# A change to a kernel

A Trainium2 kernel in Tile for eight cores. Each change is traced through the code before it is run; then its result is given, and at the end why.

## The inputs

From the reference program:

~~~python
kernel_name = 'mk_rec_standalone_d1_rec_r8_47feda'
_drawn_inputs = setup_float32
def setup_float32(seed: int=0):
    np.random.seed(seed)
    _w = jnp.asarray
    def _rec_inputs():
        import jax
        import jax.numpy as jnp
        _rk = jax.random.key(0)
        r_x = jax.random.bernoulli(jax.random.fold_in(_rk, 1), 0.0003262, (512, 12288)).astype(jnp.float32)
        return r_x
    r_x = _rec_inputs()
    def _L0_rec_setup():
        import jax, jax.numpy as jnp
        import numpy as np
        B = 256
        IN_DIM = 12288
        H1 = 256
        H2 = 32
        key = jax.random.key(0)
        ks = jax.random.split(key, 7)
        x = (jax.random.uniform(ks[0], (B, IN_DIM), dtype=jnp.float32) < 32.0 / IN_DIM).astype(jnp.float32)
        s1 = 1.0 / np.sqrt(IN_DIM)
        s2 = 1.0 / np.sqrt(H1)
        s3 = 1.0 / np.sqrt(H2)
        return {'x': x, 'W1': jax.random.normal(ks[1], (H1, IN_DIM), dtype=jnp.float32) * s1, 'b1': jax.random.normal(ks[2], (H1,), dtype=jnp.float32) * s1, 'W2': jax.random.normal(ks[3], (H2, H1), dtype=jnp.float32) * s2, 'b2': jax.random.normal(ks[4], (H2,), dtype=jnp.float32) * s2, 'Wout': jax.random.normal(ks[5], (1, H2), dtype=jnp.float32) * s3, 'bout': jax.random.normal(ks[6], (1,), dtype=jnp.float32) * s3}
    _L0_rec_all = _L0_rec_setup()
    _L0_rec_in = {k: v for k, v in _L0_rec_all.items() if k in ('W1', 'b1', 'W2', 'b2', 'Wout', 'bout')}
    del _L0_rec_all
    return {'r_x': r_x, 'L0_rec_W1': _L0_rec_in['W1'], 'L0_rec_b1': _L0_rec_in['b1'], 'L0_rec_W2': _L0_rec_in['W2'], 'L0_rec_b2': _L0_rec_in['b2'], 'L0_rec_Wout': _L0_rec_in['Wout'], 'L0_rec_bout': _L0_rec_in['bout']}
def setup_float32(seed=0):
    import zlib
    import numpy as np
    out = dict(_drawn_inputs(seed))
    spreads = {}
    factors = {'L0_rec_b1': 4.287}
    for name, (base, spread) in spreads.items():
        noise = np.random.default_rng([zlib.crc32(name.encode()), seed]).standard_normal(out[name].shape)
        drawn = base * np.exp(spread * noise) if base else spread * noise
        out[name] = jnp.asarray(drawn.astype(out[name].dtype))
    for name, factor in factors.items():
        out[name] = (out[name] * factor).astype(out[name].dtype)
    return out
def setup_inputs():
    return {k: jnp.asarray(v).astype(jnp.bfloat16) for k, v in setup_float32(0).items()}
~~~

## The kernel

This version passes the check below.

~~~python
from concourse import mybir
import concourse.bass as bass
BF = mybir.dt.bfloat16
F32 = mybir.dt.float32
ACT = mybir.ActivationFunctionType
ALU = mybir.AluOpType
AXL = ("core_a", "core_b", "hbm")
G = [list(range(8))]
def input_shard_spec():
    return {"r_x": (None, AXL), "L0_rec_W1": (None, AXL)}
def kernel(tc, ins, outs):
    nc = tc.nc
    x, w1 = ins["r_x"], ins["L0_rec_W1"]
    b1, w2, b2 = ins["L0_rec_b1"], ins["L0_rec_W2"], ins["L0_rec_b2"]
    wo, bo = ins["L0_rec_Wout"], ins["L0_rec_bout"]
    out = outs[0]
    KS = x.shape[1]
    KG = KS // 4
    NC = KG // 64
    with tc.sbuf_pool(name="sb", bufs=1) as sb, tc.psum_pool(name="mp", bufs=1) as mp, tc.psum_pool(name="ap", bufs=2) as ap:
        ident = sb.tile([128, 128], BF, name="ident")
        nc.gpsimd.memset(ident[:], 1.0)
        nc.gpsimd.affine_select(out=ident[:], in_=ident[:], compare_op=ALU.is_equal,
                                fill=0.0, base=0, pattern=[[-1, 128]], channel_multiplier=1)
        wn = [sb.tile([128, 4, KG], BF, name=f"wn{i}") for i in range(2)]
        xn = [sb.tile([128, 4, KG], BF, name=f"xn{i}") for i in range(4)]
        eng = [nc.sync, nc.scalar, nc.gpsimd]
        cnt = [0]
        def load(dst, src):
            for g in range(4):
                e = eng[cnt[0] % 3]
                cnt[0] += 1
                e.dma_start(out=dst[32 * g:32 * (g + 1), :, :],
                            in_=src[:, KG * g:KG * (g + 1)].rearrange("(q j) k -> j q k", j=32))
        load(wn[0], w1[0:128, :])
        load(xn[0], x[0:128, :])
        load(wn[1], w1[128:256, :])
        for i in range(1, 4):
            load(xn[i], x[128 * i:128 * (i + 1), :])
        w2s = sb.tile([32, 256], BF, name="w2s")
        nc.scalar.dma_start(out=w2s[:], in_=w2[:, :])
        b1b = sb.tile([128, 2], BF, name="b1b")
        nc.sync.dma_start(out=b1b[:], in_=b1[:].rearrange("(h p) -> p h", p=128))
        b2b = sb.tile([32, 1], BF, name="b2b")
        nc.scalar.dma_start(out=b2b[:], in_=b2[:].unsqueeze(1))
        wob = sb.tile([32, 1], BF, name="wob")
        nc.sync.dma_start(out=wob[:], in_=wo[:, :].rearrange("a p -> p a"))
        bob = sb.tile([1, 1], BF, name="bob")
        nc.scalar.dma_start(out=bob[:], in_=bo[:].unsqueeze(1))
        b1f = sb.tile([128, 2], F32, name="b1f")
        b2f = sb.tile([32, 1], F32, name="b2f")
        bof = sb.tile([1, 1], F32, name="bof")
        nc.gpsimd.tensor_copy(b1f[:], b1b[:])
        nc.gpsimd.tensor_copy(b2f[:], b2b[:])
        nc.gpsimd.tensor_copy(bof[:], bob[:])
        wt = [sb.tile([128, NC, 4, 32], F32, name=f"wt{i}") for i in range(2)]
        xt = [sb.tile([128, NC, 4, 32], F32, name=f"xt{i}") for i in range(4)]
        def transp(dst, src, parts=2):
            s = src[:].bitcast(F32).rearrange("p q (c i) -> p q c i", i=32)
            d = dst[:].rearrange("p c q j -> p q c j")
            st = NC // parts
            for c in range(0, NC, st):
                nc.vector.transpose(d[:, :, c:c + st, :], s[:, :, c:c + st, :])
        def view(t):
            return t[:].rearrange("p c q j -> p c (q j)").bitcast(BF).rearrange("p c (r e) -> p c r e", e=2)
        send = sb.tile([128, 8, 2, 64], BF, name="send")
        accs = {}
        def mm(b, h):
            if b not in accs:
                accs[b] = ap.tile([128, 2, 128], F32, name="acc")
            a, wv, xv = accs[b][:, h, :], view(wt[h]), view(xt[b])
            n = 0
            for c in range(NC):
                for e in range(2):
                    nc.tensor.matmul(a, wv[:, c, :, e], xv[:, c, :, e], start=(n == 0), stop=(n == 2 * NC - 1))
                    n += 1
            nc.scalar.copy(send[:, 2 * b:2 * b + 2, h, :], a.rearrange("p (s c) -> p s c", s=2))
        transp(wt[0], wn[0])
        transp(xt[0], xn[0])
        mm(0, 0)
        transp(wt[1], wn[1])
        mm(0, 1)
        for b in range(1, 4):
            transp(xt[b], xn[b])
            mm(b, 0)
            mm(b, 1)
        recv = sb.tile([128, 8, 128], BF, name="recv")
        with tc.collective(replica_groups=G, shared_outs=[recv[:]], sems=1) as cc:
            (s0,) = cc.sems
            inc = cc.remote_dma_broadcast_einops(recv[:], send[:].rearrange("p r h c -> p r (h c)"), remote_sem=s0,
                                                 rearrange="R p S c -> S p R c")
            cc.wait_inc(s0, inc, acquire=[recv[:]])
        w2t = sb.tile([128, 2, 32], BF, name="w2t")
        p2 = mp.tile([128, 2, 32], BF, name="p2")
        for h in range(2):
            nc.tensor.transpose(p2[:, h, :], w2s[:, 128 * h:128 * (h + 1)], ident[0:32, 0:32])
        nc.scalar.copy(w2t[:], p2[:])
        hs = mp.tile([128, 128], F32, name="hs")
        for r in range(8):
            nc.tensor.matmul(hs[:], ident[:], recv[:, r, :], start=(r == 0), stop=(r == 7))
        h1a = sb.tile([128, 64], BF, name="h1a")
        h1b = sb.tile([128, 64], BF, name="h1b")
        nc.vector.tensor_scalar(h1a[:], hs[:, 0:64], b1f[:, 0:1], 0.0, op0=ALU.add, op1=ALU.max)
        nc.scalar.activation(h1b[:], hs[:, 64:128], ACT.Relu, bias=b1f[:, 1:2])
        p3 = mp.tile([32, 64], F32, name="p3")
        nc.tensor.matmul(p3[:], w2t[:, 0, :], h1a[:], start=True, stop=False)
        nc.tensor.matmul(p3[:], w2t[:, 1, :], h1b[:], start=False, stop=True)
        h2 = sb.tile([32, 64], BF, name="h2")
        nc.vector.tensor_scalar(h2[:], p3[:], b2f[:], 0.0, op0=ALU.add, op1=ALU.max)
        p4 = mp.tile([1, 64], F32, name="p4")
        nc.tensor.matmul(p4[:], wob[:], h2[:], start=True, stop=True)
        y = sb.tile([1, 64], BF, name="y")
        nc.vector.tensor_scalar(y[:], p4[:], bof[:], None, op0=ALU.add)
        yall = sb.tile([1, 8, 64], BF, name="yall")
        with tc.collective(replica_groups=G, shared_outs=[yall[:]], sems=1) as cc:
            (s0,) = cc.sems
            inc = cc.remote_dma_broadcast_einops(yall[:], y[:], remote_sem=s0, repeat="R p f -> S p R f")
            cc.wait_inc(s0, inc, acquire=[yall[:]])
        nc.sync.dma_start(out=out[:, :].rearrange("(o n) c -> o (n c)", o=1), in_=yall[:].rearrange("p r f -> p (r f)"))
~~~

## The check

Each version is built for the chip and then run in the instruction-level simulator with its race detector on. The run must end, and the outputs must be finite and agree with the reference within bounds. A version can fail by a data race, a semaphore race, a deadlock, NaN or inf, wrong values, a read of memory that it has not written, or a refusal by the build. The simulator fills memory that was never written with NaN and refuses most reads of bytes that still belong to an earlier tile. Tile gives a tile its slot at its first write; tiles of one tag take their slots in the order in which the code first writes them, while other ready work may be reordered; a deadlock over slots is found when the kernel is built.

## Change 1, to the kernel above

~~~diff
--- before.py
+++ after.py
@@ -6,6 +6,8 @@
 ALU = mybir.AluOpType
 AXL = ("core_a", "core_b", "hbm")
 G = [list(range(8))]
+CH = [64, 128, 128, 128, 64]
+N_WARM = 10
 def input_shard_spec():
     return {"r_x": (None, AXL), "L0_rec_W1": (None, AXL)}
 def kernel(tc, ins, outs):
@@ -17,46 +19,53 @@
     KS = x.shape[1]
     KG = KS // 4
     NC = KG // 64
-    with tc.sbuf_pool(name="sb", bufs=1) as sb, tc.psum_pool(name="mp", bufs=1) as mp, tc.psum_pool(name="ap", bufs=2) as ap:
+    with tc.sbuf_pool(name="sb", bufs=1) as sb, tc.psum_pool(name="tp", bufs=2) as tp, \
+            tc.psum_pool(name="mp", bufs=1) as mp, tc.psum_pool(name="ap", bufs=3) as ap, tc.manual_schedule():
+        wn = sb.tile([128, 4, KG], BF, name="wn")
+        wb = sb.tile([128, KS], BF, name="wb")
+        xn = [sb.tile([128, n // 32, KG], BF, name=f"xn{i}") for i, n in enumerate(CH)]
+        def ld(e, dst, src, g):
+            e.dma_start(out=dst[32 * g:32 * (g + 1), :, :],
+                        in_=src[:, KG * g:KG * (g + 1)].rearrange("(q j) k -> j q k", j=32))
+        offs = [sum(CH[:i]) for i in range(len(CH))]
+        xsrc = [x[o:o + n, :] for o, n in zip(offs, CH)]
+        S, A, P = nc.sync, nc.scalar, nc.gpsimd
+        wa_src = w1[0:128, :]
+        ld(S, wn, wa_src, 0)
+        ld(A, wn, wa_src, 1)
+        ld(P, wn, wa_src, 2)
+        ld(S, wn, wa_src, 3)
+        A.dma_start(out=wb[:], in_=w1[128:256, :])
+        for i in range(len(CH)):
+            ld(P, xn[i], xsrc[i], 0)
+            ld(S, xn[i], xsrc[i], 1)
+            ld(A, xn[i], xsrc[i], 2)
+            ld((S, P)[i % 2], xn[i], xsrc[i], 3)
+        w2s = sb.tile([32, 256], BF, name="w2s")
+        S.dma_start(out=w2s[:], in_=w2[:, :])
+        b1b = sb.tile([128, 2], BF, name="b1b")
+        S.dma_start(out=b1b[:], in_=b1[:].rearrange("(h p) -> p h", p=128))
+        b2b = sb.tile([32, 1], BF, name="b2b")
+        S.dma_start(out=b2b[:], in_=b2[:].unsqueeze(1))
+        wob = sb.tile([32, 1], BF, name="wob")
+        S.dma_start(out=wob[:], in_=wo[:, :].rearrange("a p -> p a"))
+        bob = sb.tile([1, 1], BF, name="bob")
+        S.dma_start(out=bob[:], in_=bo[:].unsqueeze(1))
+        zer = sb.tile([128, 512], BF, name="zer")
+        nc.vector.memset(zer[:], 0.0)
+        warm = sb.tile([1, 1], F32, name="warm")
+        nc.scalar.copy(warm[:], zer[0:1, 0:1])
         ident = sb.tile([128, 128], BF, name="ident")
         nc.gpsimd.memset(ident[:], 1.0)
         nc.gpsimd.affine_select(out=ident[:], in_=ident[:], compare_op=ALU.is_equal,
                                 fill=0.0, base=0, pattern=[[-1, 128]], channel_multiplier=1)
-        wn = [sb.tile([128, 4, KG], BF, name=f"wn{i}") for i in range(2)]
-        xn = [sb.tile([128, 4, KG], BF, name=f"xn{i}") for i in range(4)]
-        eng = [nc.sync, nc.scalar, nc.gpsimd]
-        cnt = [0]
-        def load(dst, src):
-            for g in range(4):
-                e = eng[cnt[0] % 3]
-                cnt[0] += 1
-                e.dma_start(out=dst[32 * g:32 * (g + 1), :, :],
-                            in_=src[:, KG * g:KG * (g + 1)].rearrange("(q j) k -> j q k", j=32))
-        load(wn[0], w1[0:128, :])
-        load(xn[0], x[0:128, :])
-        load(wn[1], w1[128:256, :])
-        for i in range(1, 4):
-            load(xn[i], x[128 * i:128 * (i + 1), :])
-        w2s = sb.tile([32, 256], BF, name="w2s")
-        nc.scalar.dma_start(out=w2s[:], in_=w2[:, :])
-        b1b = sb.tile([128, 2], BF, name="b1b")
-        nc.sync.dma_start(out=b1b[:], in_=b1[:].rearrange("(h p) -> p h", p=128))
-        b2b = sb.tile([32, 1], BF, name="b2b")
-        nc.scalar.dma_start(out=b2b[:], in_=b2[:].unsqueeze(1))
-        wob = sb.tile([32, 1], BF, name="wob")
-        nc.sync.dma_start(out=wob[:], in_=wo[:, :].rearrange("a p -> p a"))
-        bob = sb.tile([1, 1], BF, name="bob")
-        nc.scalar.dma_start(out=bob[:], in_=bo[:].unsqueeze(1))
-        b1f = sb.tile([128, 2], F32, name="b1f")
-        b2f = sb.tile([32, 1], F32, name="b2f")
-        bof = sb.tile([1, 1], F32, name="bof")
-        nc.gpsimd.tensor_copy(b1f[:], b1b[:])
-        nc.gpsimd.tensor_copy(b2f[:], b2b[:])
-        nc.gpsimd.tensor_copy(bof[:], bob[:])
-        wt = [sb.tile([128, NC, 4, 32], F32, name=f"wt{i}") for i in range(2)]
-        xt = [sb.tile([128, NC, 4, 32], F32, name=f"xt{i}") for i in range(4)]
-        def transp(dst, src, parts=2):
-            s = src[:].bitcast(F32).rearrange("p q (c i) -> p q c i", i=32)
+        hs = mp.tile([128, 512], F32, name="hs")
+        for i in range(N_WARM):
+            nc.tensor.matmul(hs[:], zer[:, 0:128], zer[:], start=True, stop=True)
+        wt = [sb.tile([128, NC, 4, 32], F32, name="wt0"), sb.tile([128, NC, 4, 32], F32, name="wt1")]
+        xt = [sb.tile([128, NC, n // 32, 32], F32, name=f"xt{i}") for i, n in enumerate(CH)]
+        def transp(dst, src, parts):
+            s = src[:].bitcast(F32).rearrange("p q (i c) -> p q c i", i=32)
             d = dst[:].rearrange("p c q j -> p q c j")
             st = NC // parts
             for c in range(0, NC, st):
@@ -64,56 +73,61 @@
         def view(t):
             return t[:].rearrange("p c q j -> p c (q j)").bitcast(BF).rearrange("p c (r e) -> p c r e", e=2)
         send = sb.tile([128, 8, 2, 64], BF, name="send")
-        accs = {}
-        def mm(b, h):
-            if b not in accs:
-                accs[b] = ap.tile([128, 2, 128], F32, name="acc")
-            a, wv, xv = accs[b][:, h, :], view(wt[h]), view(xt[b])
-            n = 0
-            for c in range(NC):
+        transp(wt[0], wn, 2)
+        wbv = wb[:].rearrange("p (m c e) -> p c e m", e=2, c=NC)
+        w1v = view(wt[1])
+        for c in range(0, NC, 3):
+            p = tp.tile([128, 3, 2, 128], BF, name="tps")
+            for j in range(3):
                 for e in range(2):
-                    nc.tensor.matmul(a, wv[:, c, :, e], xv[:, c, :, e], start=(n == 0), stop=(n == 2 * NC - 1))
-                    n += 1
-            nc.scalar.copy(send[:, 2 * b:2 * b + 2, h, :], a.rearrange("p (s c) -> p s c", s=2))
-        transp(wt[0], wn[0])
-        transp(xt[0], xn[0])
-        mm(0, 0)
-        transp(wt[1], wn[1])
-        mm(0, 1)
-        for b in range(1, 4):
-            transp(xt[b], xn[b])
-            mm(b, 0)
-            mm(b, 1)
+                    nc.tensor.transpose(p[:, j, e, :], wbv[:, c + j, e, :], ident[:])
+            nc.scalar.copy(w1v[:, c:c + 3, :, :].rearrange("p c r e -> p c e r"), p[:])
+        for i, n in enumerate(CH):
+            transp(xt[i], xn[i], 2)
+            a = ap.tile([128, 2, 128], F32, name="acc")
+            xv = view(xt[i])
+            o = offs[i]
+            for h in range(2):
+                wv = view(wt[h])
+                m = 0
+                for c in range(NC):
+                    for e in range(2):
+                        nc.tensor.matmul(a[:, h, 0:n], wv[:, c, :, e], xv[:, c, :, e], start=(m == 0), stop=(m == 2 * NC - 1))
+                        m += 1
+                nc.scalar.copy(send[:, o // 64:(o + n) // 64, h, :], a[:, h, 0:n].rearrange("p (s c) -> p s c", c=64))
         recv = sb.tile([128, 8, 128], BF, name="recv")
-        with tc.collective(replica_groups=G, shared_outs=[recv[:]], sems=1) as cc:
-            (s0,) = cc.sems
+        yall = sb.tile([1, 8, 64], BF, name="yall")
+        b1f = sb.tile([128, 2], F32, name="b1f")
+        b2f = sb.tile([32, 1], F32, name="b2f")
+        bof = sb.tile([1, 1], F32, name="bof")
+        nc.gpsimd.tensor_copy(b1f[:], b1b[:])
+        nc.gpsimd.tensor_copy(b2f[:], b2b[:])
+        nc.gpsimd.tensor_copy(bof[:], bob[:])
+        with tc.collective(replica_groups=G, shared_outs=[recv[:], yall[:]], sems=2) as cc:
+            s0, s1 = cc.sems
             inc = cc.remote_dma_broadcast_einops(recv[:], send[:].rearrange("p r h c -> p r (h c)"), remote_sem=s0,
                                                  rearrange="R p S c -> S p R c")
             cc.wait_inc(s0, inc, acquire=[recv[:]])
-        w2t = sb.tile([128, 2, 32], BF, name="w2t")
-        p2 = mp.tile([128, 2, 32], BF, name="p2")
-        for h in range(2):
-            nc.tensor.transpose(p2[:, h, :], w2s[:, 128 * h:128 * (h + 1)], ident[0:32, 0:32])
-        nc.scalar.copy(w2t[:], p2[:])
-        hs = mp.tile([128, 128], F32, name="hs")
-        for r in range(8):
-            nc.tensor.matmul(hs[:], ident[:], recv[:, r, :], start=(r == 0), stop=(r == 7))
-        h1a = sb.tile([128, 64], BF, name="h1a")
-        h1b = sb.tile([128, 64], BF, name="h1b")
-        nc.vector.tensor_scalar(h1a[:], hs[:, 0:64], b1f[:, 0:1], 0.0, op0=ALU.add, op1=ALU.max)
-        nc.scalar.activation(h1b[:], hs[:, 64:128], ACT.Relu, bias=b1f[:, 1:2])
-        p3 = mp.tile([32, 64], F32, name="p3")
-        nc.tensor.matmul(p3[:], w2t[:, 0, :], h1a[:], start=True, stop=False)
-        nc.tensor.matmul(p3[:], w2t[:, 1, :], h1b[:], start=False, stop=True)
-        h2 = sb.tile([32, 64], BF, name="h2")
-        nc.vector.tensor_scalar(h2[:], p3[:], b2f[:], 0.0, op0=ALU.add, op1=ALU.max)
-        p4 = mp.tile([1, 64], F32, name="p4")
-        nc.tensor.matmul(p4[:], wob[:], h2[:], start=True, stop=True)
-        y = sb.tile([1, 64], BF, name="y")
-        nc.vector.tensor_scalar(y[:], p4[:], bof[:], None, op0=ALU.add)
-        yall = sb.tile([1, 8, 64], BF, name="yall")
-        with tc.collective(replica_groups=G, shared_outs=[yall[:]], sems=1) as cc:
-            (s0,) = cc.sems
-            inc = cc.remote_dma_broadcast_einops(yall[:], y[:], remote_sem=s0, repeat="R p f -> S p R f")
-            cc.wait_inc(s0, inc, acquire=[yall[:]])
+            w2t = sb.tile([128, 2, 32], BF, name="w2t")
+            p2 = tp.tile([128, 2, 32], BF, name="tps")
+            for h in range(2):
+                nc.tensor.transpose(p2[:, h, :], w2s[:, 128 * h:128 * (h + 1)], ident[0:32, 0:32])
+            nc.scalar.copy(w2t[:], p2[:])
+            for r in range(8):
+                nc.tensor.matmul(hs[:, 0:128], ident[:], recv[:, r, :], start=(r == 0), stop=(r == 7))
+            h1a = sb.tile([128, 64], BF, name="h1a")
+            h1b = sb.tile([128, 64], BF, name="h1b")
+            nc.vector.tensor_scalar(h1a[:], hs[:, 0:64], b1f[:, 0:1], 0.0, op0=ALU.add, op1=ALU.max)
+            nc.scalar.activation(h1b[:], hs[:, 64:128], ACT.Relu, bias=b1f[:, 1:2])
+            p3 = mp.tile([32, 64], F32, name="p3")
+            nc.tensor.matmul(p3[:], w2t[:, 0, :], h1a[:], start=True, stop=False)
+            nc.tensor.matmul(p3[:], w2t[:, 1, :], h1b[:], start=False, stop=True)
+            h2 = sb.tile([32, 64], BF, name="h2")
+            nc.vector.tensor_scalar(h2[:], p3[:], b2f[:], 0.0, op0=ALU.add, op1=ALU.max)
+            p4 = mp.tile([1, 64], F32, name="p4")
+            nc.tensor.matmul(p4[:], wob[:], h2[:], start=True, stop=True)
+            y = sb.tile([1, 64], BF, name="y")
+            nc.vector.tensor_scalar(y[:], p4[:], bof[:], None, op0=ALU.add)
+            inc = cc.remote_dma_broadcast_einops(yall[:], y[:], remote_sem=s1, repeat="R p f -> S p R f")
+            cc.wait_inc(s1, inc, acquire=[yall[:]])
         nc.sync.dma_start(out=out[:, :].rearrange("(o n) c -> o (n c)", o=1), in_=yall[:].rearrange("p r f -> p (r f)"))
~~~

### Trace

1. Hunks in the diff's order.
 - Constants: `CH` = 64, 128, 128, 128, 64 and `N_WARM` = 10.
 - Pools: `tp` (2), `mp` (1) and `ap` (3) in PSUM, under `tc.manual_schedule()`.
 - Loads: `wn` is one tile in the four-group layout, `wb` holds raw rows 128 to 255 of `w1`, `xn[i]` is `[128, n//32, KG]`. Small loads move to the sync queue.
 - New `zer` and `warm`, and ten matmuls into `hs`, now `[128, 512]`.
 - `transp` splits K as `(i c)` instead of `(c i)`. `wt[1]` is filled by TensorE transposes through tag `tps`.
 - The matmul loop runs over five chunks and writes `send`.
 - Two collectives become one with `s0`, `s1`, the MLP inside it. `p2` moves to tag `tps`.

2. Sizes. `r_x` is split eight ways on K, so KS = 12288/8 = 1536, KG = 384, NC = 6. With `parts=2`, st = 3 and c = 0, 3. The loop `range(0, NC, 3)` also gives c = 0, 3 with j = 0..2, covering c = 0..5.

3. PSUM space. `tps` is 3·2·128·2 = 1536 bytes, one bank, times 2 slots. `hs` is 512·4 = 2048 bytes, exactly one bank; `p3` and `p4` take one each. `acc` is 1024 bytes, padded to a bank, times 3. The sum is 2 + 3 + 3 = 8 banks of 8. It fits because the old `p2` bank is gone. SBUF stays small: `wn` and `wb` are 3072 bytes each, all `xn` together 16·768 = 12288 bytes.

4. Do the loads write every byte later read? `ld` fills partitions 32g to 32g+31 for g = 0..3, and all four calls appear for `wn` and each `xn[i]`. For i = 0, n = 64 gives q = 2, matching `n // 32`. Chunk 4 uses `(S, P)[0]` for g = 3. Offsets are 0, 64, 192, 320, 448, ending at 512. Each load writes its own quadrant, so no two overlap.

5. Does the new K order agree between the two halves of the weights and x? This is the main place for wrong values. In `transp`, `wn` at partition 32g+j, pair 6i+c holds K = 384g + 2(6i+c) + e. The 32×32 transpose puts this at partition p = 32g+i, slot c, column j. So K = 12(32g+i) + 2c + e = 12p + 2c + e. For x the same function gives the same formula with q = 2 or 4.
 `wbv` splits a row as `(m c e)` with c = 6, e = 2, so m = 128 and K = 12m + 2c + e. `nc.tensor.transpose(p[:, j, e, :], wbv[:, c + j, e, :], ident[:])` puts m on partitions and rows in columns. With m = p the formulas are identical. First trip c = 0, j = 0, e = 0: partition 1 holds K = 12 in all three. Last, c = 5, e = 1: partition 127 holds 1524 + 11 = 1535. The sum over c, e and p covers 0..1535 once.

6. Row order within `wt[1]`: `w1v[..., r, e]` gets transpose column r, which is row 128 + r. In `wt[0]`, r = 32q + j is row r. Hidden unit order is kept, so `b1f` columns and `w2t` halves remain right. `w1v[:, c:c + 3, :, :].rearrange("p c r e -> p c e r")` has shape `[128, 3, 2, 128]`, equal to `p`. Two trips cover the whole of `wt[1]`, so no NaN remains there.

7. Legality of the transposes. Input and output are both BF, and the Trainium skill says a TensorE transpose writes the input dtype uncast. It warns that 2-byte elements go out in pairs and that stepped or odd outputs land elsewhere; here each output is 128 unit-step elements at a multiple of 256 bytes, so each lands at its own address. ScalarE then reads bf16 PSUM and writes SBUF, both allowed. The DVE input now has an inner step of 6 fp32 elements with three free dims as earlier (q, c, i). The Trainium skill does not say that the DVE transpose forbids a stepped source; the output is still unit step over j.

8. Could the warm matmuls disturb `hs`? `zer` is written by `nc.vector.memset(zer[:], 0.0)` before them. All ten have `start=True` and write finite zeros. Later `start=(r == 0)` on `hs[:, 0:128]` clears the bank's bits and overwrites; r = 1..7 accumulate. Both are TensorE writes to one tile, in program order, and per the Trainium skill matmuls start and complete in that order. Columns 128 to 511 are never read.

9. Accumulation groups. `a[:, 0, 0:n]` and `a[:, 1, 0:n]` share a bank. For h = 0 the twelve matmuls run m = 0..11, `stop` at 11, before h = 1 issues its `start`. Clearing bits then leaves the finished data in place. The ScalarE copy of h = 0 against the h = 1 matmuls is the same-bank pair that Tile serializes within a tensor. For n = 64 the copy reads only columns 0..63, which were written.

10. `send` indices: 0:1, 1:3, 3:5, 5:7, 7:8, for both h. All eight rows are written. The source split `c=64` gives s = 1 or 2, matching.

11. Can slots deadlock? `acc` has five tiles on three slots: tile 3 needs the copies of tile 0, which stand earlier on ScalarE and depend only on earlier matmuls. The third `tps` tile, `p2`, needs the first copy into `w1v`, also earlier. `ident` is made on GpSimd after its DMA issues, none of which waits on compute. On ScalarE the two `w1v` copies wait for `wb`, already issued on its queue. The written order therefore satisfies every wait. The `b1f`, `b2f`, `bof` copies stand before the collective on GpSimd, so the waits there do not hold them.

12. The merged collective. Could a fast core's y arrive where a slow core still waits for h1? The first broadcast increments `s0`, the second `s1`, and `cc.wait_inc(s0, ...)` and `cc.wait_inc(s1, ...)` read different semaphores. Both destinations are named in `shared_outs=[recv[:], yall[:]]`, so their peers' readiness is covered at entry. `yall` is touched by nothing local before its wait. `acquire=[recv[:]]` precedes the `hs` matmuls, and `y` is written by VectorE before the second broadcast reads it. What `tc.collective` allows inside its body is not visible in the printed lines, so no refusal is inferred.

13. Weighing. No step found a certain fault. The riskiest new value path is the mixed layout of `wt[0]` and `wt[1]`; `"p (m c e) -> p c e m"` against `"p q (i c) -> p q c i"` closes it with K = 12p + 2c + e. The riskiest new synchronisation is the second broadcast without its own collective, closed by the separate `s1` and by `yall` in `shared_outs`. The remaining doubt is a builder rule about compute inside the collective, or the stepped DVE source. The forecast is a pass.

Verdict before the run: it passes the check (chance of passing: 83 in 100).

### Result

The version passed the check.

## Why change 1 passed

A near version was refused by the build:

~~~text
AssertionError: matmul: the stationary operand (lhsT) lowers to [[1536, 128], [384, 4], [2, 32]], which must be a [K, M] pattern with exactly one free dimension (got 3 dims including the partition dim); slice or rearrange lhsT so its free dims merge (the compiler back end: "RHS AP can only have one free dimension")
~~~

From that version to this one:

~~~diff
--- before.py
+++ after.py
@@ -66,5 +66,5 @@
         xt = [sb.tile([128, NC, n // 32, 32], F32, name=f"xt{i}") for i, n in enumerate(CH)]
         def transp(dst, src, parts):
-            s = src[:].bitcast(F32).rearrange("p q (c i) -> p q c i", i=32)
+            s = src[:].bitcast(F32).rearrange("p q (i c) -> p q c i", i=32)
             d = dst[:].rearrange("p c q j -> p q c j")
             st = NC // parts
@@ -75,5 +75,5 @@
         send = sb.tile([128, 8, 2, 64], BF, name="send")
         transp(wt[0], wn, 2)
-        wbv = wb[:].rearrange("p (g c i e) -> p g c i e", g=4, i=32, e=2)
+        wbv = wb[:].rearrange("p (m c e) -> p c e m", e=2, c=NC)
         w1v = view(wt[1])
         for c in range(0, NC, 3):
@@ -81,5 +81,5 @@
             for j in range(3):
                 for e in range(2):
-                    nc.tensor.transpose(p[:, j, e, :], wbv[:, :, c + j, :, e], ident[:])
+                    nc.tensor.transpose(p[:, j, e, :], wbv[:, c + j, e, :], ident[:])
             nc.scalar.copy(w1v[:, c:c + 3, :, :].rearrange("p c r e -> p c e r"), p[:])
         for i, n in enumerate(CH):
~~~

The likeliest break was the contraction order. Half 0 of the weights and all of x reach `wt`/`xt` through the 32×32 VectorE transpose, half 1 through TensorE transposes of `wb`, and both must put the same K on each partition and slot.

TensorE takes its stationary operand with one free dimension; that rule comes from the message. In the near version `wbv[:, :, c + j, :, e]` kept g and i apart: g steps 384 elements and i steps 2 over 32, and 32·2 = 64 is not 384, so they cannot merge. The message prints exactly that pattern, `[[1536, 128], [384, 4], [2, 32]]`.

Here `"p (m c e) -> p c e m"` leaves one free dimension, m, of count 128 and step 6·2 = 12. That alone would reorder half 1, so `transp` changes with it: `"p q (i c) -> p q c i"` gives K = 384g + 12i + 2c + e = 12(32g + i) + 2c + e, the K of m = 32g + i. Both halves and x agree.

The merged collective holds because the pushes use separate `s0` and `s1`, and `acquire=[recv[:]]` and `acquire=[yall[:]]` hold the local readers until each count is in.

On a chip. No chip run of this version is shown, and a pass in the simulator leaves that open.

The trace in hindsight. Step 5 decided the values: K = 12p + 2c + e on all three paths, recounted. The one-free-dimension rule was missed: step 7 tested the transposes' dtype and output but not the pattern of `wbv[:, c + j, e, :]` as the stationary operand. 

Step 12 left open what may stand inside `tc.collective`, and step 7 whether the VectorE transpose takes a stepped source; the build and run accept both. Step 11's "the waits there do not hold them" rests on placement; by default `cc.wait_inc` holds no engine. Step 12's word on peers' readiness rests on `shared_outs` behaviour that the printed code does not show.

To carry over. When a slice becomes the stationary operand of a TensorE transpose or matmul, check that its free dims merge into one step and count; if a new K split makes them merge, check that every other path uses the same split.
